# A change to a kernel

A Trainium2 kernel in raw Bass. Each change is traced through the code before it is run; then its result is given, and at the end why.

## The inputs

From the reference program:

~~~python
kernel_name = 'mk_vit_tower_d4_tok_img768_r4_6240df'
~~~

The reference program's inputs, by name, type and shape:

~~~text
x: float32 [16, 96, 96, 3]
L0_tok_W: float32 [768, 192]
L0_tok_class_emb: float32 [1, 1, 192]
L0_tok_pos_emb: float32 [1, 37, 192]
L0_attn_w_qkv: float32 [576, 192]
L0_attn_w_proj: float32 [192, 192]
L0_attn_b_proj: float32 [192]
L0_ffn_W_qkv: float32 [576, 192]
L0_ffn_b_qkv: float32 [576]
L0_ffn_W_gate: float32 [8, 192]
L0_ffn_b_gate: float32 [8]
L0_ffn_A: float32 [8, 16, 192]
L0_ffn_B_lora: float32 [8, 576, 16]
L0_ffn_W_proj: float32 [192, 192]
L0_ffn_b_proj: float32 [192]
L1_attn_Wq: float32 [192, 192]
L1_attn_Wk: float32 [192, 192]
L1_attn_bk: float32 [192]
L1_attn_Wv: float32 [192, 192]
L1_attn_bv: float32 [192]
L1_attn_gq: float32 [192]
L1_attn_gk: float32 [192]
L1_attn_Wo: float32 [192, 192]
L1_attn_bo: float32 [192]
L1_ffn_gumbel_weights: float32 [3]
L1_ffn_n1l_g: float32 [192]
L1_ffn_n1l_b: float32 [192]
L1_ffn_n1s_g: float32 [192]
L1_ffn_n1s_b: float32 [192]
L1_ffn_w_qkv: float32 [192, 576]
L1_ffn_w_proj: float32 [192, 192]
L1_ffn_b_proj: float32 [192]
L1_ffn_n2l_g: float32 [192]
L1_ffn_n2l_b: float32 [192]
L1_ffn_n2s_g: float32 [192]
L1_ffn_n2s_b: float32 [192]
L1_ffn_w_fc1: float32 [192, 768]
L1_ffn_b_fc1: float32 [768]
L1_ffn_w_fc2: float32 [768, 192]
L1_ffn_b_fc2: float32 [192]
L2_attn_w_qkv: float32 [192, 576]
L2_attn_w_proj: float32 [192, 192]
L2_attn_b_proj: float32 [192]
L2_ffn_weight_t: int8 [192, 192]
L2_ffn_bias: float32 [192]
L3_attn_w_qkv: float32 [192, 576]
L3_attn_b_qkv: float32 [576]
L3_attn_ln_gamma: float32 [192]
L3_attn_ln_beta: float32 [192]
L3_ffn_W1: float32 [8, 192, 768]
L3_ffn_b1: float32 [8, 768]
L3_ffn_W2: float32 [8, 768, 192]
L3_ffn_b2: float32 [8, 192]
L3_ffn_Wr: float32 [192, 8]
L3_ffn_br: float32 [8]
~~~

## The kernel

This version passes the check below. Parts that the changes do not touch are left out, as marked.

~~~python
import concourse.bass as bass
from concourse import mybir
from contextlib import ExitStack
B, TOK, D, H = 16, 37, 192, 12
HD = D // H
PAIRS = B // 2
GAP = 64
ROWS = GAP + TOK
T = B * TOK
HALF = D // 2
HH = H // 2
NG, HG = 4, 3
GR = HG * TOK
Q8 = 8
QT = Q8 * TOK
PATCH_K = 6
HID, MT = 768, 6
NE, RANK, TOPK = 8, 16, 2
# ... lines 19 to 46 left out
PARAM_AT, PCOLS = {}, 0
for _n, _w in PARAMS:
    PARAM_AT[_n] = (PCOLS, _w)
# ... lines 50 to 53 left out
P8 = PAIRS // 2
VW = H * (HD + 1)
ZEROED = 9
TILE = 128
SPARE = (TOPK * T - TOPK) // TILE
TILES = NE + SPARE
# ... lines 60 to 72 stand in the diff
          + [("C", p) for p in ("T", "K", "R", "S", "W", "X", "N", "O", "Z", "P")]
          + [("D", p) for p in ("T", "F", "S", "W", "X", "O", "Z", "P")] + [("D2", p) for p in ("T", "U", "V", "P")]
          + [("E", p) for p in ("T", "F", "S", "W", "X", "O", "Z", "P")]
# ... lines 76 to 87 left out
def phase_jobs(n, ph, q):
    cs, ps = range(2 * q, 2 * q + 2), range(P8 * q, P8 * q + P8)
# ... lines 90 to 96 left out
    if (n, ph) == ("A", "M"):
        return [("kvm", c, par) for c in cs for par in range(2)]
    if ph == "Z":
        return [("oT", n, q, s) for s in range(2)]
# ... lines 101 to 107 stand in the diff
        return [("dT", q), ("dx", q)]
    if ph in ("F", "R"):
# ... lines 110 to 128 left out
    if (n, ph) == ("D2", "P"):
        return [("back", n, c) for c in cs]
    assert ph == "P", (n, ph)
# ... lines 132 to 138 stand in the diff
    def inc(self, event):
        assert self.index[event] == self.seen, (event, self.seen)
        self.seen += 1
        return self.sem, 1
    def at(self, event):
        return self.sem, self.index[event] + 1
def build_tower(nc, patches, wpack, c128, consts, params, w8, b2e, w1, w2, out):
    F, FB = mybir.dt.float32, mybir.dt.bfloat16
    ALU, ACT, AX = mybir.AluOpType, mybir.ActivationFunctionType, mybir.AxisListType
    ctx = ExitStack()
    with ctx:
        def sb(name, shape, dt=F):
            return ctx.enter_context(nc.sbuf_tensor(name, shape, dt))
        def sem(name):
            return ctx.enter_context(nc.semaphore(name))
# ... lines 154 to 160 left out
        xn = sb("xn", [128, PAIRS, D])
        xy = sb("x2_y", [128, 2, 2, P8, D])
        x2 = [xy[:, q, 0] for q in range(2)]
        yt = [xy[:, q, 1] for q in range(2)]
        adrep = [xy[:, q].rearrange("p a c d -> p (a c d)")[:, 0:Q8 * GR].rearrange("p (i c) -> p i c", c=GR) for q in range(2)]
        nT = [sb("nT0", [128, B, GAP]), sb("nT1", [97, B, GAP])]
# ... lines 167 to 169 left out
        ar = sb("arena_e", [128, PAIRS, H * TOK])
        nrep = [[rep_raw[0:97, q, s * Q8 * GR:(s + 1) * Q8 * GR].rearrange("p (i c) -> p i c", c=GR) for s in range(2)] for q in range(2)]
        big = sb("arena_k", [128, 2, HH * T])
# ... lines 173 to 182 left out
        ones = sb("ones", [1, 128])
        disp = sb("disp", [128, PAIRS, NE])
        gsm = sb("gates", [128, 4, PAIRS * NE])
# ... lines 186 to 206 left out
        b2t = sb("expert_b2", [NE, D])
        b1cur = sb("expert_b1", [128, 2, MT])
        I32 = mybir.dt.int32
        blank = sb("blank_rows", [TILE, D])
        before = sb("before", [128, 128])
        every = sb("every", [128, 128])
        valid = sb("valid", [128, P8 * NE])
        token = sb("token", [128, PAIRS])
        begins = sb("begins", [128, COLS + 1])
        lane = sb("lane", [128, TILE])
# ... lines 217 to 245 stand in the diff
            at, width = SEG_AT[name]
            n = width if n is None else n
            return wt[0:96 + k, at + k * width + a:at + k * width + a + n]
        def con(name, rows=128):
            at, width = CONST_AT[name]
            return cst[0:rows, at:at + width]
        def prm(name, rows=128):
            at, width = PARAM_AT[name]
            return par[0:rows, at:at + width]
        ident = con("ident")
        order = job_order()
# ... lines 257 to 263 left out
        def bank(j):
            return PS[where[j][0]]
        def filled(j):
            b, k = where[j]
            return bank_filled[b], k + 1
        def evacuated(j):
            b, k = where[j]
            return bank_read[b], k + 1
# ... lines 272 to 274 left out
        def freed(j):
            return bank_read[where[j][0]], 1
        loaded = {n: sem(f"loaded_{n}") for n in ["consts", "params", "tokw", "bup", "fc2w", "w8", "b2e"]
                  + [f"patch{c}" for c in range(PAIRS // 2)] + [a for a, _ in LOADS]}
# ... lines 279 to 287 left out
        rep_ready = [Signal(sem(f"rep_ready{s}"), steps(*[(n, "T") for n in "BCDEG"])) for s in range(2)]
        adrep_ready = Signal(sem("adrep_ready"), steps(("B", "H")))
        h_plus = Signal(sem("h_plus"), steps(("C", "T"), ("D", "P"), ("F", "T"), ("G", "T")))
        smax = [(n, p) for n, q in steps(*[(n, "S") for n in "BDG"]) for p in range(P8 * q, P8 * q + P8)]
        exp_ready = Signal(sem("exp_ready"), smax)
        column = [p for _, q in steps(("C", "X")) for p in range(P8 * q, P8 * q + P8)]
# ... lines 294 to 301 left out
        gates = [(n, q) if n == "H" else q for n, q in steps(("B", "G"), ("H", "G"))]
        gate_exp = Signal(sem("gate_exp"), gates)
        disp_ready = Signal(sem("disp_ready"), gates)
# ... lines 305 to 309 left out
        octs = [q for _, q in steps(("H", "C"))]
        picked_ready = Signal(sem("picked_ready"), octs)
        spots_ready = Signal(sem("spots_ready"), octs)
        entries_ready = Signal(sem("entries_ready"), octs)
        hits_ready = Signal(sem("hits_ready"), octs)
        begins_ready = Signal(sem("begins_ready"), octs)
        x_stored = sem("x_stored")
        blank_ready, blanked, route_consts = sem("blank_ready"), sem("blanked"), sem("route_consts")
        rows_stored, plan_ready, slots_ready, spares_ready = sem("rows_stored"), sem("plan_ready"), sem("slots_ready"), sem("spares_ready")
        w1_loaded = [sem(f"w1_loaded{b}") for b in range(WSETS)]
        w2_loaded = [sem(f"w2_loaded{b}") for b in range(WSETS)]
        x_loaded = [sem(f"x_loaded{b}") for b in range(XBUFS)]
# ... lines 322 to 330 stand in the diff
        @block.sync
        def _(sp):
            sp.dma_start(tokw[:], c128[:, 0:PATCH_K * D].rearrange("p (k d) -> p k d", d=D)).then_inc(loaded["tokw"], 16)
# ... lines 334 to 339 left out
            for first, last in LOADS:
# ... lines 341 to 347 left out
                sp.dma_start(wt[96:97, a:z], wpack[96:97, d:d + z - a]).then_inc(loaded[first], 16)
                if first == "A_qkv":
                    sp.dma_start(bup[:], c128[:, PATCH_K * D:PATCH_K * D + 3 * D]).then_inc(loaded["bup"], 16)
                if first == "C_qkv":
# ... lines 352 to 357 stand in the diff
                    r = slice(64 * i, 64 * i + 64)
                    sp.dma_start(w1b[b][r, 1].rearrange("p (x i n) -> p i x n", i=2, n=128)[:, i],
# ... lines 360 to 362 left out
            def store_rows(dst, src, q, done):
                for i in range(2):
                    for a, z in ((0, 32), (32, TOK)):
                        sp.dma_start(dst[0:T].rearrange("(p i k) d -> i k p d", i=2, k=TOK)[i][a:z, P8 * q:P8 * q + P8],
                                     src[GAP * i + a:GAP * i + z, P8 * q:P8 * q + P8]).then_inc(done, 16)
# ... lines 368 to 372 left out
            sp.wait_ge(*filled(("s", "G", PAIRS - 1)))
            load_w1(2, 2)
            load_w2(2, 2)
# ... lines 376 to 385 stand in the diff
                    sp.wait_ge(plan_ready, 2)
                e = nxt if nxt < NE else sp.value_load(tile_of[0:1, 0, nxt - NE:nxt - NE + 1], min_val=0, max_val=NE - 1)
                sp.wait_ge(fc1_done, MT * (j + 1))
# ... lines 389 to 397 stand in the diff
            links = [0]
            def link(ins):
                links[0] += 1
                ins.then_inc(pool_chain, 1)
                pool.wait_ge(pool_chain, links[0])
# ... lines 403 to 457 left out
            for n, ph, q in SCHEDULE:
# ... lines 459 to 475 left out
                if (n, ph) in (("F", "T"), ("G", "T")):
                    pool.wait_ge(*xn_ready.at((n, q)))
# ... lines 478 to 514 stand in the diff
        @block.scalar
        def _(act):
            sc = nc.scalar
            links = [0]
            act.dma_start(cst[:], consts).then_inc(loaded["consts"], 16)
            def mark(ins):
                links[0] += 1
                ins.then_inc(act_chain, 1)
            def normalise(n, q):
# ... lines 524 to 530 left out
                if n == "D":
                    act.wait_ge(act_chain, links[0])
                    for p in range(P8):
                        ins = sc.activation(x2[q][0:ROWS, p], xn[0:ROWS, P8 * q + p], ACT.Identity,
# ... lines 535 to 538 left out
            def nt_copy(n, q):
                j = ("nT", n, q, 0)
                act.wait_ge(*filled(j))
                src = spaced(j)
                dst = nT[0][0:96, Q8 * q:Q8 * q + Q8, 0:TOK]
# ... lines 544 to 551 stand in the diff
                    act.wait_ge(*evacuated(j))
                    sc.activation(nrep[q][0][0:96].rearrange("p i (r k) -> p i r k", k=TOK),
                                  dst.unsqueeze(2).broadcast_to([96, Q8, HG, TOK]), ACT.Copy).then_inc(*rep_ready[0].inc((n, q)))
            def key_blocks(n, q):
# ... lines 556 to 558 left out
                src = spaced(j) if n == "C" else bank(j)[0:96, 0:QT].rearrange("p (i k) -> p i k", k=TOK)
                for x in range(HH):
                    ins = sc.activation(kblk[q][0][:, :, x], src, ACT.Copy, scale=mask[:, x:x + 1])
# ... lines 562 to 567 left out
            for n, ph, q in SCHEDULE:
# ... lines 569 to 582 left out
                if ph == "Z":
                    j = ("oT", n, q, 0)
                    act.wait_ge(*filled(j))
                    sc.activation(oT[0][0:96, Q8 * q:Q8 * q + Q8, 0:TOK], spaced(j), ACT.Copy).then_inc(*freed(j))
                if ph == "G":
# ... lines 588 to 593 stand in the diff
                    sc.activation(dX[q], bank(j)[:, 0:QT], ACT.Copy).then_inc(*freed(j))
                if ph == "F" and n != "A" or ph == "R":
# ... lines 596 to 634 left out
                if ph == "O" and n == "C":
                    for c in range(2 * q, 2 * q + 2):
# ... lines 637 to 639 left out
                        sc.activation(x2[q][0:ROWS, a:a + 2].rearrange("p c (h e) -> p (c h) e", e=HD),
                                      bank(j)[0:ROWS, 0:2 * VW].rearrange("p (c e) -> p c e", e=HD + 1)[:, :, 0:HD], ACT.Copy).then_inc(*freed(j))
                if ph == "U":
                    for br in MLP_BR[q]:
                        for m in range(MT):
# ... lines 645 to 654 stand in the diff
                    bias = prm("b1")[:, MT * j:MT * j + MT]
                else:
# ... lines 657 to 660 left out
                    sc.activation(bias, par[:, bass.ds(e * MT + PARAM_AT["b1"][0], MT)], ACT.Copy).then_inc(b1_ready, 1)
                    act.wait_ge(b1_ready, j - NE + 1)
                act.wait_ge(fc1_done, MT * (j + 1))
# ... lines 664 to 669 stand in the diff
            links = [0]
            def mark(ins):
                links[0] += 1
                ins.then_inc(dve_chain, 1)
            def settle():
                dve.wait_ge(dve_chain, links[0])
            def link(ins):
                mark(ins)
                settle()
# ... lines 679 to 694 left out
            def nt_copy(n, q):
                j = ("nT", n, q, 1)
                dve.wait_ge(*filled(j))
                src = spaced(j)
                dst = nT[1][0:96, Q8 * q:Q8 * q + Q8, 0:TOK]
                if n in ("D", "D2"):
# ... lines 701 to 708 stand in the diff
                    dve.wait_ge(*evacuated(j))
                    v.tensor_copy(nrep[q][1].rearrange("p i (r k) -> p i r k", k=TOK),
                                  nT[1][0:97, Q8 * q:Q8 * q + Q8, 0:TOK].unsqueeze(2).broadcast_to([97, Q8, HG, TOK])).then_inc(*rep_ready[1].inc((n, q)))
            def key_blocks(n, q):
# ... lines 713 to 715 left out
                src = spaced(j) if n == "C" else bank(j)[0:96, 0:QT].rearrange("p (i k) -> p i k", k=TOK)
# ... lines 717 to 756 left out
            def add_bank(j, dst, other):
                dve.wait_ge(*filled(j))
                v.tensor_tensor(dst, bank(j)[0:ROWS, 0:2 * D].rearrange("p (c d) -> p c d", d=D), other, ALU.add).then_inc(*freed(j))
# ... lines 760 to 782 left out
            def route_gate(q):
# ... lines 784 to 807 left out
                v.tensor_tensor(disp[0:ROWS, a], rank.rearrange("p (c e) -> p c e", e=NE),
                                inv.unsqueeze(2).broadcast_to([ROWS, P8, NE]), ALU.mult).then_inc(*disp_ready.inc(("H", q)))
# ... lines 810 to 816 stand in the diff
                dve.wait_ge(*evacuated(j))
                mark(v.tensor_reduce(high, at, AX.X, ALU.max))
                link(v.tensor_reduce(both, at, AX.X, ALU.add))
# ... lines 820 to 847 stand in the diff
                at = [0]
                def room(n):
                    at[0] += n
                    return plan[:, at[0] - n:at[0]]
                count, more, start, end = (room(NE) for _ in range(4))
# ... lines 853 to 859 stand in the diff
                link(v.tensor_tensor(over, count.unsqueeze(2).broadcast_to([1, NE, 4]), marks[:, 0:4].unsqueeze(1).broadcast_to([1, NE, 4]), ALU.is_gt))
                link(v.tensor_reduce(more, over, AX.X, ALU.add))
                link(v.tensor_tensor(prior, more.unsqueeze(1).broadcast_to([1, NE, NE]), con("tri", 1).rearrange("p (i j) -> p i j", j=NE), ALU.mult))
                link(v.tensor_reduce(start, prior, AX.X, ALU.add))
                link(v.tensor_tensor(end, start, more, ALU.add))
                link(v.tensor_tensor(past, end.unsqueeze(1).broadcast_to([1, SPARE, NE]), marks[:, 4:].unsqueeze(2).broadcast_to([1, SPARE, NE]), ALU.is_le))
                mark(v.tensor_reduce(expert, past, AX.X, ALU.add))
                link(v.tensor_tensor(ends, past, end.unsqueeze(1).broadcast_to([1, SPARE, NE]), ALU.mult))
                link(v.tensor_reduce(first, ends, AX.X, ALU.max))
                link(v.tensor_tensor(nth, marks[:, 4:], first, ALU.subtract))
                link(v.tensor_scalar(nth, nth, 1.0, None, ALU.add))
                link(v.scalar_tensor_tensor(row, expert, float(DEEP), nth, ALU.mult, ALU.add))
                v.tensor_scalar(tile_of[:, 0], expert, float(NE - 1), None, ALU.min).then_inc(plan_ready, 1)
                v.tensor_scalar(tile_of[:, 1], row, float(COLS - 1), None, ALU.min).then_inc(plan_ready, 1)
# ... lines 874 to 884 left out
            for n, ph, q in SCHEDULE:
# ... lines 886 to 941 left out
                if ph == "Z":
                    j = ("oT", n, q, 1)
                    dve.wait_ge(*filled(j))
                    v.tensor_copy(oT[1][0:96, Q8 * q:Q8 * q + Q8, 0:TOK], spaced(j)).then_inc(*freed(j))
                if (n, ph) == ("H", "G"):
                    if q == octs[0]:
                        dve.wait_ge(route_consts, 1)
# ... lines 949 to 954 stand in the diff
                    j = ("dT", q)
                    dve.wait_ge(*filled(j))
# ... lines 957 to 1054 left out
                if n == "G2":
                    dve.wait_ge(*xn_ready.at((n, q)))
                    dve.wait_ge(*h_plus.at(("G", q)))
                    for c in cs:
                        a = x2[q][0:ROWS, 2 * c - P8 * q:2 * c - P8 * q + 2]
                        link(v.tensor_tensor(a, a, prm("gamma", ROWS).unsqueeze(1).broadcast_to([ROWS, 2, D]), ALU.mult))
                        v.tensor_tensor(h[0:ROWS, 2 * c:2 * c + 2], h[0:ROWS, 2 * c:2 * c + 2], a, ALU.add).then_inc(*g_done.inc(c))
# ... lines 1062 to 1071 stand in the diff
                    dve.wait_ge(fc1_done, MT * (j - 1))
                v.tensor_copy(xT[j % 2][:, 0], PS[6 + j % 2][:, 0:TILE]).then_inc(xT_copied, 1)
                for i in range(2):
# ... lines 1075 to 1086 stand in the diff
                    copy_x(j + 1)
# ... lines 1088 to 1093 stand in the diff
            done = [0]
            def start_job(j):
                assert order[done[0]] == j, (order[done[0]], j)
                done[0] += 1
                b, k = where[j]
                if k:
                    pe.wait_ge(bank_read[b], k)
                return PS[b]
            def end_job(j, last):
                last.then_inc(bank_filled[where[j][0]], 1)
            def wait_evacuated(*jobs):
                for j in jobs:
                    pe.wait_ge(*evacuated(j))
            def keep_busy(j, n):
                b, k = where[j]
                if k:
                    pe.wait_ge(bank_read[b], k)
                for _ in range(n):
                    mm(PS[b][:, 0:128], ident, ident, start=True, stop=True)
            def transposes(j, src, s):
# ... lines 1114 to 1125 stand in the diff
            def pair_cols(t, k, p):
                return t[k][0:96 + k].rearrange("p i k -> p (i k)")[:, 128 * p:128 * p + ROWS]
# ... lines 1128 to 1179 left out
            for n, ph, q in SCHEDULE:
                kind = KIND.get(n)
                cs, ps8 = range(2 * q, 2 * q + 2), range(P8 * q, P8 * q + P8)
                if n == "tok":
# ... lines 1184 to 1191 left out
                    if q == 0:
                        pe.wait_ge(loaded["consts"], 16)
                if ph == "T":
                    if (n, q) in IDLE_T:
# ... lines 1196 to 1202 stand in the diff
                    wait_evacuated(("nT", n, q, 0), ("nT", n, q, 1))
                    for s in range(2):
# ... lines 1205 to 1233 left out
                if ph == "Z":
                    wait_evacuated(*[("o", n, c) for c in cs])
# ... lines 1236 to 1248 stand in the diff
                    keep_busy(("cum", q), IDLE_CUM)
                    pe.wait_ge(*picked_ready.at(q))
# ... lines 1251 to 1270 stand in the diff
                    for p in range(P8):
                        for k in range(2):
# ... lines 1273 to 1397 left out
                elif ph == "P" and n in KIND:
# ... lines 1399 to 1401 left out
                    for c in cs:
                        ps = start_job(("p", n, c))
                        for i in range(2):
                            for k in range(2):
# ... lines 1406 to 1432 stand in the diff
                    turn_x(j + 1)
# ... lines 1434 to 1467 left out
    xt = x.transpose(3, 0, 2, 1).reshape(128, PAIRS, 2, PATCH_K, 36)
# ... lines 1469 to 1475 left out
        at, width = table[name]
# ... lines 1477 to 1495 left out
    params = np.zeros((128, PCOLS), f32)
    for name, src in (("n1l_g", "L1_ffn_n1l_g"), ("n1l_b", "L1_ffn_n1l_b"), ("n1s_g", "L1_ffn_n1s_g"), ("n1s_b", "L1_ffn_n1s_b"),
                      ("n2l_g", "L1_ffn_n2l_g"), ("n2l_b", "L1_ffn_n2l_b"), ("n2s_g", "L1_ffn_n2s_g"), ("n2s_b", "L1_ffn_n2s_b"),
                      ("gq", "L1_attn_gq"), ("gk", "L1_attn_gk"), ("b_fc2", "L1_ffn_b_fc2")):
        cput(params, PARAM_AT, name, a[src].reshape(2, 96).T)
    hg = np.zeros((128, 3, NE), f32)
# ... lines 1502 to 1505 left out
    for name, src in (("gumbel", "L1_ffn_gumbel_weights"), ("bias_q", "L2_ffn_bias"), ("gamma", "L3_attn_ln_gamma"), ("beta", "L3_attn_ln_beta")):
# ... lines 1507 to 1527 left out
~~~

## The check

Each version is built for the chip and then run in the instruction-level simulator with its race detector on. The run must end, and the outputs must be finite and agree with the reference within bounds. A version can fail by a data race, a semaphore race, a deadlock, NaN or inf, wrong values, a read of memory that it has not written, or a refusal by the build. The simulator fills memory that was never written with NaN and refuses most reads of bytes that still belong to an earlier tile. The race detector takes semaphore waits and drains, with what follows from them, as order. Queue order serves between TensorE's matmuls and transposes, except in the row-tile case below; on another engine it does not order a compute instruction's write after an earlier compute instruction's read, whatever the distance. It also counts as data races, when nothing orders them, two engines on one PSUM bank and 32-partition quadrant, reads included; two matmuls from different row tiles of one tiling mode into one bank and quadrant; and two Pool instructions in which different Q7 cores both read or both write the same 16 partitions, the cores being counted from each operand's start partition. A wait on an engine's compute instruction covers its earlier compute instructions. Most reads of SBUF or PSUM bytes last written under another tensor's name are refused, padding included.

## Change 1, to the kernel above

~~~diff
--- before.py
+++ after.py
@@ -60,13 +60,15 @@
 DEEP = -(-T // TILE)
 COLS = NE * DEEP + 1
 XBUFS = 6
+YBUFS = 3
+HALVES = 2
 LOADED_BY = {"A": "A_qkv", "B": "B_qkv", "C": "C_qkv", "D": "D_qkv", "E": "E_qkv"}
 MLP_BR = [(0,), (0, 1, 2)]
 KEEP = [D, D // 2, D // 3]
-IDLE_T = {("B", 1): 11, ("D", 1): 8, ("F", 1): 25, ("G", 1): 9, ("H", 0): 10, ("H", 1): 12}
+IDLE_T = {("B", 1): 11, ("D", 1): 8, ("F", 1): 25, ("G", 1): 9, ("H", 0): 16, ("H", 1): 8}
 IDLE_R = 19
 IDLE_O = {("B", 0): 12, ("C", 0): 12, ("C", 1): 15, ("G", 1): 14}
-IDLE_CUM, IDLE_SLOT, IDLE_ROWS = 9, 6, 8
+IDLE_CUM = 8
 PHASES = ([("tok", "P")]
           + [("A", p) for p in ("T", "F", "M", "O", "Z", "P")]
           + [("B", p) for p in ("T", "G", "H", "F", "S", "W", "X", "O", "Z", "P")]
@@ -101,7 +103,7 @@
     if (n, ph) == ("H", "G"):
         return [("gate", n, q)]
     if (n, ph) == ("H", "C"):
-        return [("cum", q)] + [("table",)] * q
+        return [("cum", q), ("count", q)] + [("rows",), ("gates",)] * q + [("eT", q)] + [("eb", c) for c in cs]
     if ph == "G":
         return [("gate", q), ("a", q)]
     if ph == "H":
@@ -132,7 +134,7 @@
     return [("p", n, c) for c in cs]
 def job_order():
     jobs = [j for step in SCHEDULE for j in phase_jobs(*step)]
-    return jobs + [("count",), ("eT", 0), ("eT", 1)] + [("eb", c) for c in range(PAIRS // 2)]
+    return jobs
 class Signal:
     def __init__(self, sem, events):
         self.sem, self.index, self.seen = sem, {e: i for i, e in enumerate(events)}, 0
@@ -217,29 +219,34 @@
         spare_row = sb("spare_row", [128, 1])
         base = sb("region_base", [1, P8 * NE])
         picked = sb("picked", [128, PAIRS, NE])
-        spot = sb("spot", [128, PAIRS, TOPK])
-        share = sb("share", [128, PAIRS, TOPK])
+        spot = sb("spot", [128, TOPK, PAIRS])
+        share = sb("share", [128, TOPK, PAIRS])
         taken = sb("taken", [128, 3, P8 * NE])
         total = sb("spot_total", [128, P8])
-        past_begin = sb("past_begin", [128, P8 * TOPK, COLS + 1])
+        past_begin = sb("past_begin", [128, TOPK * P8, COLS + 1])
         depth = sb("depth", [128, P8 * TOPK])
         hit = ar[:].rearrange("p c x -> p (c x)")[:, 0:PAIRS * TOPK * TILE].rearrange("p (x s) -> p x s", s=TILE)
         entry = vblk_raw[:, 0:PAIRS * TOPK * 3 * COLS].rearrange("p (x w c) -> p x w c", w=3, c=COLS)
+        hgw = sb("h_gate_w", [97, 2, NE])
+        offset = sb("region_offset", [1, P8 * NE])
         unused = sb("unused", [128, COLS])
-        slot_row = sb("slot_row", [128, COLS], I32)
+        slot_at = sb("slot_at", [128, 2, COLS], I32)
+        slot_row = slot_at[:, 0]
         slot_gate = sb("slot_gate", [128, COLS])
-        tile_row = sb("tile_row", [128, SPARE], I32)
+        tile_at = sb("tile_at", [128, 2, SPARE], I32)
         tile_gate = sb("tile_gate", [128, SPARE])
         plan = sb("plan", [1, NE * (NE + 4) + 2 * SPARE * NE + 4 * NE + 4 * SPARE])
         marks = sb("marks", [1, 4 + SPARE])
         tile_of = sb("tile_of", [1, 2, SPARE], I32)
         xt = [big[:, 0, D * b:D * (b + 1)] for b in range(XBUFS)]
         xT = [big[:, 0, XBUFS * D + 2 * TILE * b:XBUFS * D + 2 * TILE * (b + 1)].rearrange("p (k t) -> p k t", k=2) for b in range(2)]
-        yb = [big[:, 0, XBUFS * D + 4 * TILE + D * b:XBUFS * D + 4 * TILE + D * (b + 1)] for b in range(3)]
+        yb = [big[:, 0, XBUFS * D + 4 * TILE + D * b:XBUFS * D + 4 * TILE + D * (b + 1)] for b in range(YBUFS)]
         hT = [rep_raw[:, b, 0:MT * TILE].rearrange("p (m t) -> p m t", t=TILE) for b in range(2)]
         wset = [wt[:, W_AT:W_AT + WSET], wt[:, W_AT + WSET:W_AT + 2 * WSET], big[:, 1, 0:WSET]]
         w1b = [x[:, 0:2 * HID].rearrange("p (k n) -> p k n", k=2) for x in wset]
         w2b = [x[:, 2 * HID:].rearrange("p (m d) -> p m d", d=D) for x in wset]
+        FLAT = T * D // 128
+        sum_h, *done_rows = (ar[:].rearrange("p c x -> p (c x)")[:, k * FLAT:(k + 1) * FLAT] for k in range(TOPK + 1))
         eT = [x2[q][0:NE].rearrange("p c d -> p (c d)")[:, 0:P8 * 128].rearrange("p (c t) -> p c t", t=128) for q in range(2)]
         PS = [ctx.enter_context(nc.psum_tensor(f"bank{b}", [128, 512], F)) for b in range(8)]
         def w(name, k, a=0, n=None):
@@ -322,9 +329,22 @@
         b1_ready = sem("b1_ready")
         xT_filled, xT_copied = sem("xT_filled"), sem("xT_copied")
         fc1_done, gelu_done = sem("fc1_done"), sem("gelu_done")
-        fc2_done, y_ready, added, stored = sem("fc2_done"), sem("y_ready"), sem("added"), sem("stored")
+        fc2_done, y_ready, stored = sem("fc2_done"), sem("y_ready"), sem("stored")
+        scattered = [sem(f"scattered{b}") for b in range(YBUFS)]
+        h_back = sem("h_back")
+        gates_in = Signal(sem("gates_in"), octs)
+        offset_ready = sem("offset_ready")
+        h_gate_loaded, back = sem("h_gate_loaded"), [[sem(f"back{k}_{i}") for i in range(HALVES)] for k in range(TOPK)]
+        summed = sem("summed")
         rows_x = nc.dram_tensor("rows_x", (T + TILE, D), F).ap()
-        rows_out = nc.dram_tensor("rows_out", (T + TILE, D), F).ap()
+        rows_y = nc.dram_tensor("rows_y", (TOPK * T, D), F).ap()
+        rows_h = nc.dram_tensor("rows_h", (T, D), F).ap()
+        def flat(rows):
+            return rows.rearrange("a d -> (a d)").rearrange("(p x) -> p x", p=128)
+        flat_y = [flat(rows_y[k * T:(k + 1) * T]) for k in range(TOPK)]
+        def wait_scattered(engine):
+            for b in range(YBUFS):
+                engine.wait_ge(scattered[b], 16 * len(range(b, TILES, YBUFS)))
         block = ctx.enter_context(nc.Block())
         def spaced(j, rows=96):
             return bank(j)[0:rows, :].rearrange("p (i k) -> p i k", k=GAP)[:, :, 0:TOK]
@@ -352,6 +372,10 @@
                     sp.dma_start(fc2w[:], c128[:, PATCH_K * D + 3 * D:].rearrange("p (m d) -> p m d", d=D)).then_inc(loaded["fc2w"], 16)
             sp.wait_ge(blank_ready, 1)
             sp.dma_start(rows_x[T:], blank[:]).then_inc(blanked, 16)
+            hat = PARAM_AT["h_gate"][0]
+            for dst, src in ((hgw[0:96, 0], params[0:96, hat:hat + NE]), (hgw[0:32, 1], params[96:128, hat:hat + NE]),
+                             (hgw[32:96, 1], params[0:64, hat + NE:hat + 2 * NE]), (hgw[96:97, 1], params[0:1, hat + 2 * NE:hat + 3 * NE])):
+                sp.dma_start(dst, src).then_inc(h_gate_loaded, 16)
             def load_w1(e, b):
                 sp.dma_start(w1b[b][:, 0], w1[e][:, 0]).then_inc(w1_loaded[b], 16)
                 for i in range(2):
@@ -376,10 +400,11 @@
             for q in octs:
                 sp.wait_ge(*xn_ready.at(("H", q)))
                 store_rows(rows_x, xn, q, x_stored)
-            for q in octs:
                 for c in range(2 * q, 2 * q + 2):
                     sp.wait_ge(*evacuated(("eb", c)))
-                store_rows(rows_out, h, q, rows_stored)
+                store_rows(rows_h, h, q, rows_stored)
+            sp.wait_ge(rows_stored, 16 * 4 * len(octs))
+            sp.dma_start(sum_h, flat(rows_h)).then_inc(h_back, 16)
             for j in range(TILES - WSETS):
                 nxt = j + WSETS
                 if nxt == NE:
@@ -389,9 +414,14 @@
                 load_w1(e, nxt % WSETS)
                 sp.wait_ge(fc2_done, j + 1)
                 load_w2(e, nxt % WSETS)
-            sp.wait_ge(added, 16 * TILES)
-            sp.dma_start(out.rearrange("(a b) d -> a (b d)", a=16), rows_out[0:T].rearrange("(a b) d -> a (b d)", a=16)).then_inc(stored, 16)
-            sp.wait_ge(stored, 16)
+            wait_scattered(sp)
+            part = [slice(FLAT // HALVES * i, FLAT // HALVES * (i + 1)) for i in range(HALVES)]
+            for i in range(HALVES):
+                sp.dma_start(done_rows[0][:, part[i]], flat_y[0][:, part[i]]).then_inc(back[0][i], 16)
+            for i in range(HALVES):
+                sp.wait_ge(summed, i + 1)
+                sp.dma_start(flat(out)[:, part[i]], sum_h[:, part[i]]).then_inc(stored, 16)
+            sp.wait_ge(stored, 16 * HALVES)
         @block.gpsimd
         def _(pool):
             g = nc.gpsimd
@@ -478,37 +508,38 @@
                     add_to_h(n, q, prm("bias_q" if n == "F" else "beta", ROWS).unsqueeze(1).broadcast_to([ROWS, P8, D]))
                 if (n, ph) == ("H", "C"):
                     pool.wait_ge(*begins_ready.at(q))
-                    col, m = entry[0:ROWS, TOPK * P8 * q:TOPK * P8 * q + TOPK * P8], TOPK * P8
-                    link(g.tensor_tensor(col[:, :, 2], past_begin[0:ROWS, :, 0:COLS], past_begin[0:ROWS, :, 1:], ALU.subtract))
-                    which = token[0:ROWS, P8 * q:P8 * q + P8].unsqueeze(2).unsqueeze(3).broadcast_to([ROWS, P8, TOPK, COLS])
-                    link(g.tensor_tensor(col[:, :, 0].rearrange("p (c k) x -> p c k x", k=TOPK), col[:, :, 2].rearrange("p (c k) x -> p c k x", k=TOPK), which, ALU.mult))
+                    n_ = TOPK * P8
+                    cols = entry[0:ROWS, n_ * q:n_ * q + n_]
+                    link(g.tensor_tensor(cols[:, :, 1], past_begin[0:ROWS, :, 0:COLS], past_begin[0:ROWS, :, 1:], ALU.subtract))
+                    which = token[0:ROWS, P8 * q:P8 * q + P8].unsqueeze(1).unsqueeze(3).broadcast_to([ROWS, TOPK, P8, COLS])
+                    row, busy = (cols[:, :, x].rearrange("p (k c) x -> p k c x", k=TOPK) for x in range(2))
+                    g.tensor_tensor(row, busy, which, ALU.mult).then_inc(*entries_ready.inc(q))
                     pool.wait_ge(*spots_ready.at(q))
-                    gate = share[0:ROWS, P8 * q:P8 * q + P8].rearrange("p c k -> p (c k)").unsqueeze(2).broadcast_to([ROWS, m, COLS])
-                    g.tensor_tensor(col[:, :, 1], col[:, :, 2], gate, ALU.mult).then_inc(*entries_ready.inc(q))
+                    gate = share[0:ROWS, :, P8 * q:P8 * q + P8].unsqueeze(3).broadcast_to([ROWS, TOPK, P8, COLS])
+                    g.tensor_tensor(cols[:, :, 2].rearrange("p (k c) x -> p k c x", k=TOPK), busy, gate, ALU.mult).then_inc(*gates_in.inc(q))
                     pool.wait_ge(*entries_ready.at(q))
+                    pool.wait_ge(*gates_in.at(q))
+            def index(k, j):
+                return slot_at[:, k, DEEP * j:DEEP * j + 1] if j < NE else tile_at[:, k, j - NE:j - NE + 1]
             def gather(j):
-                at = slot_row[:, DEEP * j:DEEP * j + 1] if j < NE else tile_row[:, j - NE:j - NE + 1]
-                g.indirect_dma_start(xt[j % XBUFS], None, rows_x, bass.IndirectOffsetOnAxis(at, 0),
+                g.indirect_dma_start(xt[j % XBUFS], None, rows_x, bass.IndirectOffsetOnAxis(index(0, j), 0),
                                      bounds_check=T + TILE - 1).then_inc(x_loaded[j % XBUFS], 16)
-            pool.wait_ge(slots_ready, 1)
             pool.wait_ge(blanked, 16)
             pool.wait_ge(x_stored, 16 * 4 * len(octs))
+            pool.wait_ge(slots_ready, 1)
             for j in range(XBUFS):
                 gather(j)
+            pool.wait_ge(slots_ready, 2)
             pool.wait_ge(plan_ready, 2)
             for j in range(SPARE):
                 col = pool.value_load(tile_of[0:1, 1, j:j + 1], min_val=0, max_val=COLS - 1)
-                g.tensor_copy(tile_row[:, j:j + 1], slot_row[:, bass.ds(col, 1)]).then_inc(spares_ready, 1)
+                g.tensor_copy(tile_at[:, :, j:j + 1], slot_at[:, :, bass.ds(col, 1)]).then_inc(spares_ready, 1)
                 g.tensor_copy(tile_gate[:, j:j + 1], slot_gate[:, bass.ds(col, 1)]).then_inc(spares_ready, 1)
             pool.wait_ge(spares_ready, 2 * SPARE)
-            pool.wait_ge(rows_stored, 16 * 4 * len(octs))
             for j in range(TILES):
                 pool.wait_ge(y_ready, j + 1)
-                if j:
-                    pool.wait_ge(added, 16 * j)
-                at = slot_row[:, DEEP * j:DEEP * j + 1] if j < NE else tile_row[:, j - NE:j - NE + 1]
-                g.indirect_dma_start(rows_out, bass.IndirectOffsetOnAxis(at, 0), yb[j % 3], None,
-                                     bounds_check=T + TILE - 1, compute_op=ALU.add).then_inc(added, 16)
+                g.indirect_dma_start(rows_y, bass.IndirectOffsetOnAxis(index(1, j), 0), yb[j % YBUFS], None,
+                                     bounds_check=TOPK * T - 1, oob_is_err=False).then_inc(scattered[j % YBUFS], 16)
                 if j + XBUFS < TILES:
                     pool.wait_ge(xT_filled, j + 1)
                     gather(j + XBUFS)
@@ -544,8 +575,6 @@
                 if n in ("D", "D2"):
                     ln = ("n1" if n == "D" else "n2") + ("l" if q == 0 else "s")
                     sc.activation(dst, src, ACT.Identity, bias=prm(ln + "_b", 96)[:, 0:1], scale=prm(ln + "_g", 96)[:, 0:1]).then_inc(*freed(j))
-                elif n == "H":
-                    sc.activation(nT[0][:, Q8 * q:Q8 * q + Q8, 0:TOK], spaced(j, 128), ACT.Copy).then_inc(*freed(j))
                 else:
                     sc.activation(dst, src, ACT.Copy).then_inc(*freed(j))
                 if n in "BCDEG":
@@ -588,6 +617,10 @@
                     act.wait_ge(*evacuated(("gate", n, q) if n == "H" else ("gate", q)))
                     a = slice(P8 * NE * q, P8 * NE * q + P8 * NE)
                     sc.activation(gsm[0:ROWS, 1, a], gsm[0:ROWS, 0, a], ACT.Exp).then_inc(*gate_exp.inc((n, q) if n == "H" else q))
+                if (n, ph) == ("H", "C"):
+                    j = ("eT", q)
+                    act.wait_ge(*filled(j))
+                    sc.activation(eT[q][:, :, 0:ROWS], bank(j)[0:NE, :].rearrange("p (c t) -> p c t", t=128)[:, :, 0:ROWS], ACT.Copy).then_inc(*freed(j))
                 if ph == "H":
                     j = ("dx", q)
                     act.wait_ge(*filled(j))
@@ -645,10 +678,6 @@
                             j = ("f1", q, br, m)
                             act.wait_ge(*filled(j))
                             sc.activation(hid[q][br][:, m], bank(j)[:, 0:QT], ACT.Gelu, bias=prm("b_fc1")[:, m:m + 1]).then_inc(*freed(j))
-            for q in range(2):
-                j = ("eT", q)
-                act.wait_ge(*filled(j))
-                sc.activation(eT[q][:, :, 0:ROWS], bank(j)[0:NE, :].rearrange("p (c t) -> p c t", t=128)[:, :, 0:ROWS], ACT.Copy).then_inc(*freed(j))
             for j in range(TILES):
                 b = j % 2
                 if j < NE:
@@ -664,6 +693,10 @@
                 for m in range(MT):
                     sc.activation(hT[b][:, m], PS[2 * b + m % 2][:, TILE * (m // 2):TILE * (m // 2) + TILE], ACT.Gelu,
                                   bias=bias[:, m:m + 1]).then_inc(gelu_done, 1)
+            wait_scattered(act)
+            for i in range(HALVES):
+                part = slice(FLAT // HALVES * i, FLAT // HALVES * (i + 1))
+                act.dma_start(done_rows[1][:, part], flat_y[1][:, part]).then_inc(back[1][i], 16)
         @block.vector
         def _(dve):
             v = nc.vector
@@ -701,8 +734,6 @@
                     ln = ("n1" if n == "D" else "n2") + ("l" if q == 0 else "s")
                     v.tensor_scalar(dst, src, prm(ln + "_g", 96)[:, 1:2], prm(ln + "_b", 96)[:, 1:2],
                                     ALU.mult, ALU.add).then_inc(*freed(j))
-                elif n == "H":
-                    v.tensor_copy(nT[1][0:D - 128, Q8 * q:Q8 * q + Q8, 0:TOK], spaced(j, D - 128)).then_inc(*freed(j))
                 else:
                     v.tensor_copy(dst, src).then_inc(*freed(j))
                 if n in "BCDEG":
@@ -810,7 +841,7 @@
             def route_spots(q):
                 j, a, m, n = ("cum", q), slice(P8 * q, P8 * q + P8), P8 * NE, TOPK * P8
                 at, last, part = (taken[0:ROWS, x].rearrange("p (c e) -> p c e", e=NE) for x in range(3))
-                low, high = (spot[0:ROWS, a, x] for x in range(TOPK))
+                low, high = (spot[0:ROWS, x, a] for x in range(TOPK))
                 both = total[0:ROWS]
                 dve.wait_ge(*filled(j))
                 v.tensor_tensor(taken[0:ROWS, 0], bank(j)[0:ROWS, 0:m], picked[0:ROWS, a].rearrange("p c e -> p (c e)"), ALU.mult).then_inc(*freed(j))
@@ -820,28 +851,37 @@
                 link(v.tensor_tensor(low, both, high, ALU.subtract))
                 if q != octs[0]:
                     dve.wait_ge(*entries_ready.at(octs[0]))
-                spots = spot[0:ROWS, a].rearrange("p c k -> p (c k)")
-                v.tensor_tensor(past_begin[0:ROWS], spots.unsqueeze(2).broadcast_to([ROWS, n, COLS + 1]),
-                                begins[0:ROWS].unsqueeze(1).broadcast_to([ROWS, n, COLS + 1]), ALU.is_ge).then_inc(*begins_ready.inc(q))
+                spots = spot[0:ROWS, :, a]
+                v.tensor_tensor(past_begin[0:ROWS].rearrange("p (k c) x -> p k c x", k=TOPK), spots.unsqueeze(3).broadcast_to([ROWS, TOPK, P8, COLS + 1]),
+                                begins[0:ROWS].unsqueeze(1).unsqueeze(1).broadcast_to([ROWS, TOPK, P8, COLS + 1]), ALU.is_ge).then_inc(*begins_ready.inc(q))
+                dve.wait_ge(*begins_ready.at(q))
+                link(v.tensor_reduce(depth[0:ROWS], past_begin[0:ROWS], AX.X, ALU.add))
+                deep = depth[0:ROWS].rearrange("p (k c) -> p k c", k=TOPK)
+                link(v.scalar_tensor_tensor(deep, deep, -float(TILE), spots, ALU.mult, ALU.add))
+                v.tensor_tensor(hit[0:ROWS, n * q:n * q + n], depth[0:ROWS].unsqueeze(2).broadcast_to([ROWS, n, TILE]),
+                                lane[0:ROWS].unsqueeze(1).broadcast_to([ROWS, n, TILE]), ALU.is_equal).then_inc(*hits_ready.inc(q))
                 mark(v.tensor_tensor(last, at, high.unsqueeze(2).broadcast_to([ROWS, P8, NE]), ALU.is_equal))
                 dve.wait_ge(*disp_ready.at(("H", q)))
                 settle()
                 link(v.tensor_tensor(part, last, disp[0:ROWS, a], ALU.mult))
-                mark(v.tensor_reduce(share[0:ROWS, a, 1], part, AX.X, ALU.add))
+                mark(v.tensor_reduce(share[0:ROWS, 1, a], part, AX.X, ALU.add))
                 link(v.tensor_tensor(last, disp[0:ROWS, a], part, ALU.subtract))
-                v.tensor_reduce(share[0:ROWS, a, 0], last, AX.X, ALU.add).then_inc(*spots_ready.inc(q))
-                dve.wait_ge(*begins_ready.at(q))
-                link(v.tensor_reduce(depth[0:ROWS], past_begin[0:ROWS], AX.X, ALU.add))
-                link(v.scalar_tensor_tensor(depth[0:ROWS], depth[0:ROWS], -float(TILE), spots, ALU.mult, ALU.add))
-                v.tensor_tensor(hit[0:ROWS, n * q:n * q + n], depth[0:ROWS].unsqueeze(2).broadcast_to([ROWS, n, TILE]),
-                                lane[0:ROWS].unsqueeze(1).broadcast_to([ROWS, n, TILE]), ALU.is_equal).then_inc(*hits_ready.inc(q))
+                v.tensor_reduce(share[0:ROWS, 0, a], last, AX.X, ALU.add).then_inc(*spots_ready.inc(q))
                 dve.wait_ge(*hits_ready.at(q))
-            def slot_tables():
-                j = ("table",)
+                dve.wait_ge(*spots_ready.at(q))
+            def slot_rows():
+                j = ("rows",)
                 dve.wait_ge(*filled(j))
-                row, gate, busy = (bank(j)[:, COLS * x:COLS * x + COLS] for x in range(3))
+                row, busy = (bank(j)[:, COLS * x:COLS * x + COLS] for x in range(2))
                 link(v.tensor_scalar(unused[:], busy, 1.0, spare_row[:], ALU.subtract, ALU.mult))
-                v.tensor_tensor(slot_row[:], row, unused[:], ALU.add).then_inc(slots_ready, 1)
+                v.tensor_tensor(slot_row, row, unused[:], ALU.add).then_inc(slots_ready, 1)
+                v.scalar_tensor_tensor(unused[:], row, float(T), unused[:], ALU.add, ALU.add).then_inc(*freed(j))
+                dve.wait_ge(*evacuated(j))
+            def slot_gates():
+                j = ("gates",)
+                dve.wait_ge(*filled(j))
+                first, gate = (bank(j)[:, COLS * x:COLS * x + COLS] for x in range(2))
+                v.scalar_tensor_tensor(slot_at[:, 1], first, -float(T), unused[:], ALU.mult, ALU.add).then_inc(slots_ready, 1)
                 v.tensor_copy(slot_gate[:], gate).then_inc(*freed(j))
                 dve.wait_ge(*evacuated(j))
             def plan_tiles():
@@ -853,7 +893,7 @@
                 expert, first, nth, row = (room(SPARE) for _ in range(4))
                 over, prior = room(4 * NE).rearrange("p (e i) -> p e i", i=4), room(NE * NE).rearrange("p (e j) -> p e j", j=NE)
                 past, ends = (room(SPARE * NE).rearrange("p (t e) -> p t e", e=NE) for _ in range(2))
-                j = ("count",)
+                j = ("count", octs[1])
                 dve.wait_ge(*filled(j))
                 v.tensor_copy(count, bank(j)[0:1, 0:NE]).then_inc(*freed(j))
                 dve.wait_ge(*evacuated(j))
@@ -949,6 +989,17 @@
                     route_gate(q)
                 elif (n, ph) == ("H", "C"):
                     route_spots(q)
+                    if q == octs[0]:
+                        j = ("count", q)
+                        dve.wait_ge(*filled(j))
+                        v.tensor_tensor(offset[:].rearrange("p (c e) -> p c e", e=NE), base[:].rearrange("p (c e) -> p c e", e=NE),
+                                        bank(j)[0:1, 0:NE].unsqueeze(1).broadcast_to([1, P8, NE]), ALU.add).then_inc(*freed(j))
+                    else:
+                        slot_rows()
+                        slot_gates()
+                        plan_tiles()
+                    for c in cs:
+                        add_bank(("eb", c), h[0:ROWS, 2 * c:2 * c + 2], h[0:ROWS, 2 * c:2 * c + 2])
                 elif ph == "G":
                     gating(q, ("gate", q), ROWS, P8, P8 * q, et_raw[:, q, 1:3].rearrange("p g t -> p (g t)"))
                 if ph == "H":
@@ -1062,10 +1113,6 @@
                         pair_stats(n, c)
                 if (n, ph) in NEXT_LN:
                     moments(NEXT_LN[n, ph], q)
-            slot_tables()
-            plan_tiles()
-            for c in range(PAIRS // 2):
-                add_bank(("eb", c), h[0:ROWS, 2 * c:2 * c + 2], h[0:ROWS, 2 * c:2 * c + 2])
             def copy_x(j):
                 dve.wait_ge(xT_filled, j + 1)
                 if j >= 2:
@@ -1075,12 +1122,12 @@
                     v.tensor_copy(xT[j % 2][64 * i:64 * i + 64, 1], PS[6 + j % 2][0:64, TILE:2 * TILE]).then_inc(xT_copied, 1)
             def weigh_y(j):
                 dve.wait_ge(fc2_done, j + 1)
-                if j >= 3:
-                    dve.wait_ge(added, 16 * (j - 2))
+                if j >= YBUFS:
+                    dve.wait_ge(scattered[j % YBUFS], 16 * (j // YBUFS))
                 if j == NE:
                     dve.wait_ge(spares_ready, 2 * SPARE)
                 gate = slot_gate[:, DEEP * j:DEEP * j + 1] if j < NE else tile_gate[:, j - NE:j - NE + 1]
-                v.tensor_scalar(yb[j % 3], PS[4 + j % 2][:, 0:D], gate, None, ALU.mult).then_inc(y_ready, 1)
+                v.tensor_scalar(yb[j % YBUFS], PS[4 + j % 2][:, 0:D], gate, None, ALU.mult).then_inc(y_ready, 1)
             copy_x(0)
             for j in range(TILES):
                 if j + 1 < TILES:
@@ -1088,6 +1135,15 @@
                 if j:
                     weigh_y(j - 1)
             weigh_y(TILES - 1)
+            dve.wait_ge(h_back, 16)
+            for i in range(HALVES):
+                part = slice(FLAT // HALVES * i, FLAT // HALVES * (i + 1))
+                for k in range(TOPK):
+                    dve.wait_ge(back[k][i], 16)
+                    ins = v.tensor_tensor(sum_h[:, part], sum_h[:, part], done_rows[k][:, part], ALU.add)
+                    if k < TOPK - 1:
+                        link(ins)
+                ins.then_inc(summed, 1)
         @block.tensor
         def _(pe):
             mm = nc.tensor.matmul
@@ -1114,12 +1170,6 @@
                 ps = start_job(j)
                 for p in range(P8):
                     last = nc.tensor.transpose(ps[0:96, 128 * p:128 * p + ROWS], src[0:ROWS, p, 96 * s:96 * s + 96], ident[0:ROWS, 0:ROWS])
-                end_job(j, last)
-            def expert_transposes(j, src, s):
-                ps = start_job(j)
-                for p in range(P8):
-                    rows = 128 if s == 0 else D - 128
-                    last = nc.tensor.transpose(ps[0:rows, 128 * p:128 * p + ROWS], src[0:ROWS, p, 128 * s:128 * s + rows], ident[0:ROWS, 0:ROWS])
                 end_job(j, last)
             def nt(k, q):
                 return nT[k][0:96 + k, Q8 * q:Q8 * q + Q8, 0:TOK]
@@ -1196,7 +1246,7 @@
                         keep_busy(("nT", n, q, 0), IDLE_T[n, q])
                     pe.wait_ge(*xn_ready.at((n, q)))
                     for s in range(2):
-                        (expert_transposes if n == "H" else transposes)(("nT", n, q, s), x2[q] if n in ("D", "D2") else xn[:, P8 * q:P8 * q + P8], s)
+                        transposes(("nT", n, q, s), x2[q] if n in ("D", "D2") else xn[:, P8 * q:P8 * q + P8], s)
                     if n in LOADED_BY and q == 0:
                         pe.wait_ge(loaded[LOADED_BY[n]], 32)
                 if (n, ph) == ("A", "F"):
@@ -1236,13 +1286,13 @@
                     for s in range(2):
                         transposes(("oT", n, q, s), x2[q], s)
                 if (n, ph) == ("H", "G"):
+                    if q == octs[0]:
+                        pe.wait_ge(h_gate_loaded, 64)
                     wait_evacuated(("nT", n, q, 0), ("nT", n, q, 1))
                     ps = start_job(("gate", n, q))
-                    hg = prm("h_gate").rearrange("p (k e) -> p k e", k=3)
                     for p in ps8:
-                        cols = [t[:].rearrange("p i k -> p (i k)")[:, 128 * p:128 * p + ROWS] for t in nT]
-                        for x, (a, wg) in enumerate(((cols[0], hg[:, 0]), (cols[1][0:D - 128], hg[0:D - 128, 1]), (ones[:, 0:ROWS], hg[0:1, 2]))):
-                            last = mm(ps[0:ROWS, NE * (p % P8):NE * (p % P8) + NE], a, wg, start=(x == 0), stop=(x == 2))
+                        for k in range(2):
+                            last = mm(ps[0:ROWS, NE * (p % P8):NE * (p % P8) + NE], pair_cols(nT, k, p), hgw[0:96 + k, k], start=(k == 0), stop=(k == 1))
                     end_job(("gate", n, q), last)
                 elif (n, ph) == ("H", "C"):
                     pe.wait_ge(route_consts, 1)
@@ -1251,20 +1301,46 @@
                     ps = start_job(("cum", q))
                     w8_ = P8 * NE
                     mm(ps[0:ROWS, 0:w8_], before[0:ROWS, 0:ROWS], picked[0:ROWS, P8 * q:P8 * q + P8].rearrange("p c e -> p (c e)"), start=True, stop=False)
-                    for r in range(P8 * (q + 1) - 1):
-                        to = max(r + 1 - P8 * q, 0)
-                        mm(ps[0:ROWS, NE * to:w8_], every[0:ROWS, 0:ROWS], picked[0:ROWS, r:r + 1].broadcast_to([ROWS, P8 - to, NE]), start=False, stop=False)
-                    end_job(("cum", q), mm(ps[0:ROWS, 0:w8_], ones[:, 0:ROWS], base[:], start=False, stop=True))
+                    for r in range(P8 - 1):
+                        mm(ps[0:ROWS, NE * (r + 1):w8_], every[0:ROWS, 0:ROWS], picked[0:ROWS, P8 * q + r:P8 * q + r + 1].broadcast_to([ROWS, P8 - 1 - r, NE]),
+                           start=False, stop=False)
                     if q:
-                        keep_busy(("table",), IDLE_SLOT)
-                        ps = start_job(("table",))
-                        n_ = PAIRS * TOPK
-                        for x in range(n_):
-                            if x % (n_ // 2) == 0:
-                                pe.wait_ge(*hits_ready.at(x // (n_ // 2)))
-                                pe.wait_ge(*entries_ready.at(x // (n_ // 2)))
-                            last = mm(ps[:, 0:3 * COLS], hit[0:ROWS, x], entry[0:ROWS, x].rearrange("p w c -> p (w c)"), start=(x == 0), stop=(x == n_ - 1))
-                        end_job(("table",), last)
+                        wait_evacuated(("count", octs[0]))
+                    end_job(("cum", q), mm(ps[0:ROWS, 0:w8_], ones[:, 0:ROWS], (offset if q else base)[:], start=False, stop=True))
+                    ps = start_job(("count", q))
+                    for r in range(P8 * (q + 1)):
+                        last = mm(ps[0:1, 0:NE], every[0:ROWS, 0:1], picked[0:ROWS, r], start=(r == 0), stop=(r == P8 * (q + 1) - 1))
+                    end_job(("count", q), last)
+                    if q:
+                        n_ = TOPK * P8
+                        ps = start_job(("rows",))
+                        for o in octs:
+                            pe.wait_ge(*hits_ready.at(o))
+                            pe.wait_ge(*entries_ready.at(o))
+                            for x in range(n_ * o, n_ * o + n_):
+                                last = mm(ps[:, 0:2 * COLS], hit[0:ROWS, x], entry[0:ROWS, x, 0:2].rearrange("p w c -> p (w c)"), start=(x == 0), stop=(x == 2 * n_ - 1))
+                        end_job(("rows",), last)
+                        ps = start_job(("gates",))
+                        for o in octs:
+                            pe.wait_ge(*gates_in.at(o))
+                        for k in range(TOPK):
+                            for o in octs:
+                                for x in range(n_ * o + P8 * k, n_ * o + P8 * k + P8):
+                                    last = mm(ps[:, COLS * k:2 * COLS], hit[0:ROWS, x], entry[0:ROWS, x, 1 + k:3].rearrange("p w c -> p (w c)"),
+                                              start=(x == 0), stop=(x == 2 * n_ - 1))
+                        end_job(("gates",), last)
+                    pe.wait_ge(*disp_ready.at(("H", q)))
+                    ps = start_job(("eT", q))
+                    for r in range(P8):
+                        last = nc.tensor.transpose(ps[0:NE, 128 * r:128 * r + ROWS], disp[0:ROWS, P8 * q + r], ident[0:ROWS, 0:ROWS])
+                    end_job(("eT", q), last)
+                    pe.wait_ge(loaded["b2e"], 16)
+                    wait_evacuated(("eT", q))
+                    for c in cs:
+                        ps = start_job(("eb", c))
+                        for i in range(2):
+                            last = mm(ps[0:ROWS, D * i:D * i + D], eT[q][:, (2 * c + i) % P8, 0:ROWS], b2t[:], start=True, stop=True)
+                        end_job(("eb", c), last)
                 elif ph == "G":
                     wait_evacuated(("nT", n, q, 0), ("nT", n, q, 1))
                     ps = start_job(("gate", q))
@@ -1406,27 +1482,7 @@
                                 wp = wps[0:96 + k, k] if n == "D" and q == 1 else w(n + "_proj", k)
                                 last = mm(ps[0:ROWS, D * i:D * i + D], pair_cols(oT, k, 2 * c + i), wp, start=(k == 0), stop=(k == 1))
                         end_job(("p", n, c), last)
-            ps = start_job(("count",))
-            for r in range(PAIRS):
-                last = mm(ps[0:1, 0:NE], every[0:ROWS, 0:1], picked[0:ROWS, r], start=(r == 0), stop=(r == PAIRS - 1))
-            end_job(("count",), last)
-            for q in range(2):
-                pe.wait_ge(*disp_ready.at(("H", q)))
-                ps = start_job(("eT", q))
-                for r in range(P8):
-                    last = nc.tensor.transpose(ps[0:NE, 128 * r:128 * r + ROWS], disp[0:ROWS, P8 * q + r], ident[0:ROWS, 0:ROWS])
-                end_job(("eT", q), last)
-            pe.wait_ge(loaded["b2e"], 16)
-            for c in range(PAIRS // 2):
-                q = 2 * c // P8
-                wait_evacuated(("eT", q))
-                ps = start_job(("eb", c))
-                for i in range(2):
-                    last = mm(ps[0:ROWS, D * i:D * i + D], eT[q][:, (2 * c + i) % P8, 0:ROWS], b2t[:], start=True, stop=True)
-                end_job(("eb", c), last)
             wait_evacuated(*[max((j for j in order if where[j][0] == b), key=lambda j: where[j][1]) for b in range(8)])
-            for _ in range(IDLE_ROWS):
-                mm(PS[6][:, 0:128], ident, ident, start=True, stop=True)
             turn_x(0)
             for j in range(TILES):
                 if j + 1 < TILES:
~~~

### Trace

1. Hunks in order.
 - Constants: YBUFS 3, HALVES 2, new idle counts.
 - Job order: count, rows, gates, eT and eb move into (H,C).
 - Tensors: spot/share become [128,TOPK,PAIRS]; new hgw, offset, slot_at, tile_at; sum_h and done_rows lie in `ar`.
 - Semaphores: scattered[3], h_back, gates_in, h_gate_loaded, back, summed. DRAM: rows_y, rows_h.
 - Sync: hgw loads, rows_h store and reload, final halves.
 - Pool: entry columns are row, busy, gate; scatter without accumulate.
 - ACT: H copies take 96 rows; eT moves; it loads back[1].
 - DVE: route_spots is reordered; slot_rows and slot_gates replace slot_tables; a final sum is added.
 - PE: gate uses hgw; cum, count, rows, gates, eT, eb.

2. Do jobs and issue order agree? phase_jobs at q=0 gives cum, count, eT, eb0, eb1; at q=1 it gives cum, count, rows, gates, eT, eb2, eb3. PE starts jobs in exactly that order, so the assertion in start_job holds. For q=1 cum holds its group open across `wait_evacuated(("count", octs[0]))`, and DVE frees count 0 in route (H,C,0) without needing cum 1. No cycle forms.

3. Does the DVE order match? At q=0: route_spots, offset, two add_bank. At q=1: route_spots, slot_rows, slot_gates, plan_tiles, add_bank. plan_tiles waits on ("count", 1), issued by PE before rows; PE's rows need hits_ready and entries_ready, whose increments come before or beside DVE's wait. gates needs gates_in, which Pool gives after spots_ready. That closes the loop without a cycle.

4. Are the hgw bytes right? h_gate was three chunks: rows 0–127, rows 128–191, and a bias row. The loads put rows 0–95 in k=0, 96–127 in k=1 rows 0–31, 128–191 in rows 32–95, and the bias in row 96. Four DMAs give 64, and PE waits for 64. pair_cols takes 97 rows of nT for k=1; the writer of its row 96 is among left-out lines, though nrep already reads `nT[1][0:97...]` in the passing code.

5. Is past_begin overwritten early at q=1? DVE waits `entries_ready.at(octs[0])`. That increment sits on Pool's row product, after the linked subtract that read past_begin. depth's own read is linked before the scalar op, and hits_ready is waited at the end of q=0. `last` and `part` are covered by the added `dve.wait_ge(*spots_ready.at(q))`. Closed.

6. Does the Pool share of entry race? busy is linked before the row product and the gate product; all start at partition 0 with 101 rows, so each core serves its own partitions. The row and gate outputs are disjoint columns. PE waits entries_ready for columns 0:2 and gates_in for column 2. Closed.

7. Is slot arithmetic right? For an occupied slot, busy=1 makes unused 0, so slot_row is the token row. The third op makes unused = row+T; slot_at[:,1] = row+T−T·first, thus row for the first choice and row+T for the second. For an empty slot the target should exceed 1183 and be dropped if spare_row holds the negative spare index; its fill is left out. The gates matmuls put first in columns 0:41 and both gates in 41:82, with start only at x=0. The later columns find clear bits or accumulate properly, as the Trainium skill's PSUM page describes for has_written. Values hold.

8. Are the slot_rows accesses ordered? The lines are:
 `link(v.tensor_scalar(unused[:], busy, 1.0, spare_row[:], ...))` writes unused and waits.
 `v.tensor_tensor(slot_row, row, unused[:], ALU.add).then_inc(slots_ready, 1)` reads all 128×41 of unused; no DVE wait follows.
 `v.scalar_tensor_tensor(unused[:], row, float(T), unused[:], ALU.add, ALU.add).then_inc(*freed(j))` writes all of unused.
 Question: what orders the write after the second op's read? The second op increments slots_ready, but only Pool waits on it. There is no mark, no settle and no drain between the two. The later `dve.wait_ge(*evacuated(j))` stands after the write. The check's terms say queue order outside TensorE does not order a write after an earlier read, at any distance. The two accesses are to the same bytes on the same partitions, so this is an unordered pair on every schedule. The Trainium skill's VectorE page warns likewise that the pipeline drain does not stand in for a semaphore in a same-engine dependency, though its measurement is of a read after a write.

9. Would slot_at suffer too? slot_row occupies slot_at[:,0], the later op slot_at[:,1]: disjoint. slot_gates reads unused after `dve.wait_ge(*evacuated(j))`, so the read of the new value is ordered. Only the step 8 pair stays open.

10. Does sum_h collide with hit? FLAT = 592·192/128 = 888; three blocks end at 2664 of 3552. The load of sum_h waits rows_stored 128, which follows eb2 and eb3 evacuated, hence PE's earlier hit reads. done_rows come after all scatters. hit lies in the same tensor name. Closed.

11. Does add_bank in (H,C) meet readers of h? nT filled by PE follows xn_ready for that q, so normalise has read h. The rows_h store waits each eb evacuated. Closed on the printed lines.

12. Do scatter and yb order? For j=3, weigh_y waits scattered[0]≥16, one DMA in flight per buffer and semaphore. wait_scattered asks for 16·len(range(b, TILES, 3)) per buffer. Spare count is (1184−2)//128 = 9, TILES 17, so 6, 6 and 5 scatters. Rows of rows_y are distinct by token and rank, and the out-of-range ones are dropped.

13. Is the final sum ordered? Half i waits h_back and back[k][i]; k=0 is linked before k=1 reads the same part; the two halves are disjoint. summed reaches 1 then 2, each waited by sync before its store. Closed.

14. Weighing. Everything traced closes except step 8, where slot_rows overwrites `unused` right after another VectorE instruction reads it, with no wait between. It does not depend on timing, since no path of waits joins them. The values themselves would likely come out right in program order, so the forecast is a report by the race detector rather than wrong numbers. What remains uncertain is whether an unseen line changes this, and none can stand inside the fully printed function body.

Verdict before the run: it fails with a data race (chance of passing: 14 in 100).

### Result

The version passed the check. It also gave the right result on a Trainium2 chip.

## Why change 1 passed

A near version failed with a data race:

~~~text
RaceCondition: Single-core race (core 0)
WRITE(rows_y) without proper synchronization with prior op WRITE(rows_y) that updates scattered1 to 16, but this WRITE only waited on scattered1 >= 0. Both are SDMA packets (numbered per (queue, engine) ring, over the whole run, in the order their producers registered them): prior is packet #8 on SWDGE queue 0 (qPoolDynamic) engine 11; current is packet #10 on SWDGE queue 0 (qPoolDynamic) engine 11: same ring (engine 11), but no packet from #8 up to (not including) #10 carries DMB or WB, and a bit on the later packet itself orders nothing before it. Remedy: DMB or WB on the earlier packet (or  [cut]
[cut]
~~~

From that version to this one:

~~~diff
--- before.py
+++ after.py
@@ -338,9 +338,9 @@
         summed = sem("summed")
         rows_x = nc.dram_tensor("rows_x", (T + TILE, D), F).ap()
-        rows_y = nc.dram_tensor("rows_y", (TOPK * (T + TILE), D), F).ap()
+        rows_y = nc.dram_tensor("rows_y", (TOPK * T, D), F).ap()
         rows_h = nc.dram_tensor("rows_h", (T, D), F).ap()
         def flat(rows):
             return rows.rearrange("a d -> (a d)").rearrange("(p x) -> p x", p=128)
-        flat_y = [flat(rows_y[k * (T + TILE):k * (T + TILE) + T]) for k in range(TOPK)]
+        flat_y = [flat(rows_y[k * T:(k + 1) * T]) for k in range(TOPK)]
         def wait_scattered(engine):
             for b in range(YBUFS):
@@ -540,5 +540,5 @@
                 pool.wait_ge(y_ready, j + 1)
                 g.indirect_dma_start(rows_y, bass.IndirectOffsetOnAxis(index(1, j), 0), yb[j % YBUFS], None,
-                                     bounds_check=TOPK * (T + TILE) - 1, oob_is_err=False).then_inc(scattered[j % YBUFS], 16)
+                                     bounds_check=TOPK * T - 1, oob_is_err=False).then_inc(scattered[j % YBUFS], 16)
                 if j + XBUFS < TILES:
                     pool.wait_ge(xT_filled, j + 1)
@@ -876,11 +876,11 @@
                 link(v.tensor_scalar(unused[:], busy, 1.0, spare_row[:], ALU.subtract, ALU.mult))
                 v.tensor_tensor(slot_row, row, unused[:], ALU.add).then_inc(slots_ready, 1)
-                v.tensor_tensor(unused[:], row, unused[:], ALU.add).then_inc(*freed(j))
+                v.scalar_tensor_tensor(unused[:], row, float(T), unused[:], ALU.add, ALU.add).then_inc(*freed(j))
                 dve.wait_ge(*evacuated(j))
             def slot_gates():
                 j = ("gates",)
                 dve.wait_ge(*filled(j))
-                second, gate = (bank(j)[:, COLS * x:COLS * x + COLS] for x in range(2))
-                v.scalar_tensor_tensor(slot_at[:, 1], second, float(T + TILE), unused[:], ALU.mult, ALU.add).then_inc(slots_ready, 1)
+                first, gate = (bank(j)[:, COLS * x:COLS * x + COLS] for x in range(2))
+                v.scalar_tensor_tensor(slot_at[:, 1], first, -float(T), unused[:], ALU.mult, ALU.add).then_inc(slots_ready, 1)
                 v.tensor_copy(slot_gate[:], gate).then_inc(*freed(j))
                 dve.wait_ge(*evacuated(j))
@@ -1324,9 +1324,9 @@
                         for o in octs:
                             pe.wait_ge(*gates_in.at(o))
-                        for k in (1, 0):
+                        for k in range(TOPK):
                             for o in octs:
                                 for x in range(n_ * o + P8 * k, n_ * o + P8 * k + P8):
-                                    last = mm(ps[:, COLS * (1 - k):2 * COLS], hit[0:ROWS, x], entry[0:ROWS, x, 2 - k:3].rearrange("p w c -> p (w c)"),
-                                              start=(k == 1 and x == P8), stop=(k == 0 and x == n_ + P8 - 1))
+                                    last = mm(ps[:, COLS * k:2 * COLS], hit[0:ROWS, x], entry[0:ROWS, x, 1 + k:3].rearrange("p w c -> p (w c)"),
+                                              start=(x == 0), stop=(x == 2 * n_ - 1))
                         end_job(("gates",), last)
                     pe.wait_ge(*disp_ready.at(("H", q)))
~~~

The riskiest place is the Pool scatter into `rows_y`. It waits on `y_ready` alone, so scatters from different `yb` buffers can be in flight together, and nothing orders them if they name one row. An occupied slot names one token and choice: `slot_gates` leaves `row` for the first choice and `row + T` for the second. An empty slot has `row`, `busy` and `first` 0, so its index is `spare_row`'s term plus `T`. That term is likely at least `T` (its fill is not printed, but `rows_x` has `T + TILE` rows), giving at least 1184. `bounds_check=TOPK * T - 1, oob_is_err=False` admits only up to 1183, so empty slots write nothing.

The near version sized `rows_y` at `TOPK * (T + TILE)` and bounded it there, so empty slots of different tiles wrote the same spare rows. Its message shows two unordered writes on `rows_y`, the later having waited only for `scattered1 >= 0`; it does not name the rows; likely tile 1's scatter against tile 2's or 3's, since `weigh_y` holds tile 4 until `scattered[1]` reaches 16.

The rule is the message's, and the Trainium skill's DMA page agrees: two writes of the same bytes, as here, are ordered by a completion semaphore, not merely by sharing a ring.

The trace in hindsight. Step 8 went wrong, and the verdict of step 14, which rests on it, went wrong too. Step 8 took `v.scalar_tensor_tensor(unused[:], row, float(T), unused[:], ALU.add, ALU.add)` after `v.tensor_tensor(slot_row, row, unused[:], ALU.add)` as a certain report. No printed wait joins them and the check's wording covers a write after an earlier read, yet the run reported nothing. The step assumed that wording reaches this in-place, same-order pair; why it was accepted is not shown. The page it cited measured only a read after a write, as the step itself admitted. The same page has the next op start once the pipe empties, though one that is not held may start earlier. The printed code alone does not settle this.

Step 7 is loose too: the first matmul writes both column groups with `start=(x == 0)`, so later ones simply accumulate. Steps 7 and 12 did reach the deciding bound, but 7 left the spare index conditional and 14 did not rank it.

To carry over. When scatters in flight together may share a filler row, work out the filler index and check that the bound drops it. Do not call a same-engine overwrite a certain failure from a page that measured only a read after a write.
